# Layer 0 feed-forward residual add split between the vector engine and GpSimd, with layer norm statistics one tile behind

A Trainium2 kernel in raw Bass, reviewed for correctness before it was run.

## The reference

~~~python
import numpy as np
import jax
import jax.numpy as jnp
def _softmax(x, axis=-1):
    return jax.nn.softmax(x, axis=axis)
def _gelu(x):
    return jax.nn.gelu(x, approximate=True)
def _silu(x):
    return jax.nn.silu(x)
def _sigmoid(x):
    return jax.nn.sigmoid(x)
def _layernorm(x, axis=-1, eps=1e-05):
    m = jnp.mean(x, axis=axis, keepdims=True)
    v = jnp.var(x, axis=axis, keepdims=True)
    return (x - m) / jnp.sqrt(v + eps)
def _scatter_add(tgt, idx, src, axis=0):
    return tgt.at[idx].add(src)
def _segment_sum(src, seg, n):
    return jax.ops.segment_sum(src, seg, n)
kernel_name = 'mk_adaln_d2_jaxref_r8_9ab8e8'
def setup_inputs(seed: int=0):
    np.random.seed(seed)
    _w = jnp.asarray
    def _L0_attn_setup():
        import jax, jax.numpy as jnp
        import numpy as np
        B, S, D = (2, 256, 512)
        NH, NKV = (32, 8)
        HD = D // NH
        NREP = NH // NKV
        SCALE = HD ** (-0.5)
        key = jax.random.key(seed)
        kx, kq, kk, kv, ko = jax.random.split(key, 5)
        s = 0.02
        return {'x': jax.random.normal(kx, (B, S, D), dtype=jnp.float32), 'wq': jax.random.normal(kq, (D, NH * HD), dtype=jnp.float32) * s, 'wk': jax.random.normal(kk, (D, NKV * HD), dtype=jnp.float32) * s, 'wv': jax.random.normal(kv, (D, NKV * HD), dtype=jnp.float32) * s, 'wo': jax.random.normal(ko, (NH * HD, D), dtype=jnp.float32) * s}
    _L0_attn_in = _L0_attn_setup()
    def _L0_ffn_setup():
        import jax, jax.numpy as jnp
        import numpy as np
        IN_F = 512
        OUT_F = 512
        RANK = 8
        NUM_EXPERTS = 64
        TOP_K = 16
        ROUTER_DIM = 16
        ALPHA = 32
        SCALING = ALPHA / TOP_K
        BOTTLENECK = NUM_EXPERTS * RANK
        key = jax.random.key(seed)
        ks = jax.random.split(key, 5)
        x = jax.random.normal(ks[0], (4, 512, IN_F), dtype=jnp.float32)
        bound_a = float(np.sqrt(6.0 / IN_F))
        A_w = jax.random.uniform(ks[1], (BOTTLENECK, IN_F), jnp.float32, -bound_a, bound_a)
        B_w = jax.random.normal(ks[2], (OUT_F, BOTTLENECK), dtype=jnp.float32) * 0.02
        Wq_w = jax.random.normal(ks[3], (ROUTER_DIM, IN_F), dtype=jnp.float32) * 0.02
        keys = jax.random.normal(ks[4], (NUM_EXPERTS, ROUTER_DIM), dtype=jnp.float32) * 0.01
        return {'x': x, 'A_w': A_w, 'B_w': B_w, 'Wq_w': Wq_w, 'keys': keys}
    _L0_ffn_in = _L0_ffn_setup()
    _L0_c = _w((lambda *s: np.random.randn(*s).astype(np.float32) * 0.05)(2, 512))
    _L0_wmod = _w((lambda *s: np.random.randn(*s).astype(np.float32) * 0.05)(512, 6 * 512) * 512 ** (-0.5))
    def _L1_attn_setup():
        import jax, jax.numpy as jnp
        import numpy as np
        NF4 = jnp.array([-1.0, -0.6961928009986877, -0.5250730514526367, -0.39491748809814453, -0.28444138169288635, -0.18477343022823334, -0.09105003625154495, 0.0, 0.07958029955625534, 0.16093020141124725, 0.24611230194568634, 0.33791524171829224, 0.44070982933044434, 0.5626170039176941, 0.7229568362236023, 1.0], dtype=jnp.float32)
        BLOCK = 64
        def _dequant(codes, scales):
            w = NF4[codes]
            O, I = w.shape
            w = w.reshape(O, I // BLOCK, BLOCK) * scales[:, :, None]
            return w.reshape(O, I)
        def _lin_lora(x, W, A, B):
            base = jnp.einsum('bsh,oh->bso', x, W)
            lora = jnp.einsum('bsr,or->bso', jnp.einsum('bsh,rh->bsr', x, A), B)
            return base + lora
        H, I, R, BT, S = (512, 1792, 16, 2, 256)
        key = jax.random.key(seed)
        ks = jax.random.split(key, 12)
        x = jax.random.normal(ks[0], (BT, S, H), jnp.float32)
        codes_attn = jax.random.randint(ks[1], (4, H, H), 0, 16, jnp.int32)
        scales_attn = jax.random.uniform(ks[2], (4, H, H // BLOCK), jnp.float32) * 0.02
        codes_gu = jax.random.randint(ks[3], (2, I, H), 0, 16, jnp.int32)
        scales_gu = jax.random.uniform(ks[4], (2, I, H // BLOCK), jnp.float32) * 0.02
        codes_down = jax.random.randint(ks[5], (H, I), 0, 16, jnp.int32)
        scales_down = jax.random.uniform(ks[6], (H, I // BLOCK), jnp.float32) * 0.02
        lora_A_h = jax.random.normal(ks[7], (6, R, H), jnp.float32) * 0.02
        lora_A_down = jax.random.normal(ks[8], (R, I), jnp.float32) * 0.02
        lora_B_attn = jax.random.normal(ks[9], (4, H, R), jnp.float32) * 0.02
        lora_B_gu = jax.random.normal(ks[10], (2, I, R), jnp.float32) * 0.02
        lora_B_down = jax.random.normal(ks[11], (H, R), jnp.float32) * 0.02
        return dict(x=x, codes_attn=codes_attn, scales_attn=scales_attn, codes_gu=codes_gu, scales_gu=scales_gu, codes_down=codes_down, scales_down=scales_down, lora_A_h=lora_A_h, lora_A_down=lora_A_down, lora_B_attn=lora_B_attn, lora_B_gu=lora_B_gu, lora_B_down=lora_B_down)
    _L1_attn_in = _L1_attn_setup()
    def _L1_ffn_setup():
        import jax, jax.numpy as jnp
        import numpy as np
        BLOCK = 64
        NF4_CODE = jnp.array([-1.0, -0.6961928009986877, -0.5250730514526367, -0.39491748809814453, -0.28444138169288635, -0.18477343022823334, -0.09105003625154495, 0.0, 0.07958029955625534, 0.16093020141124725, 0.24611230194568634, 0.33791524171829224, 0.44070982933044434, 0.5626170039176941, 0.7229568362236023, 1.0], dtype=jnp.float32)
        def dequant_nf4(q, absmax, shape):
            w = NF4_CODE[q.reshape(-1)]
            w = w.reshape(-1, BLOCK) * absmax[:, None]
            return w.reshape(shape)
        key = jax.random.key(seed)
        ks = jax.random.split(key, 7)
        HD, M = (512, 1792)
        nblk = HD * M // BLOCK
        x = jax.random.normal(ks[0], (2, 256, HD), dtype=jnp.float32)
        gate_q = jax.random.randint(ks[1], (M, HD), 0, 16, dtype=jnp.int32)
        up_q = jax.random.randint(ks[2], (M, HD), 0, 16, dtype=jnp.int32)
        down_q = jax.random.randint(ks[3], (HD, M), 0, 16, dtype=jnp.int32)
        gate_absmax = jax.random.uniform(ks[4], (nblk,), dtype=jnp.float32) * 0.05
        up_absmax = jax.random.uniform(ks[5], (nblk,), dtype=jnp.float32) * 0.05
        down_absmax = jax.random.uniform(ks[6], (nblk,), dtype=jnp.float32) * 0.05
        return {'x': x, 'gate_q': gate_q, 'gate_absmax': gate_absmax, 'up_q': up_q, 'up_absmax': up_absmax, 'down_q': down_q, 'down_absmax': down_absmax}
    _L1_ffn_in = _L1_ffn_setup()
    _L1_c = _w((lambda *s: np.random.randn(*s).astype(np.float32) * 0.05)(2, 512))
    _L1_wmod = _w((lambda *s: np.random.randn(*s).astype(np.float32) * 0.05)(512, 6 * 512) * 512 ** (-0.5))
    _d = {'L0_attn_x': _L0_attn_in['x'], 'L0_attn_wq': _L0_attn_in['wq'], 'L0_attn_wk': _L0_attn_in['wk'], 'L0_attn_wv': _L0_attn_in['wv'], 'L0_attn_wo': _L0_attn_in['wo'], 'L0_ffn_A_w': _L0_ffn_in['A_w'], 'L0_ffn_B_w': _L0_ffn_in['B_w'], 'L0_ffn_Wq_w': _L0_ffn_in['Wq_w'], 'L0_ffn_keys': _L0_ffn_in['keys'], 'L0_c': _L0_c, 'L0_wmod': _L0_wmod, 'L1_attn_codes_attn': _L1_attn_in['codes_attn'], 'L1_attn_scales_attn': _L1_attn_in['scales_attn'], 'L1_attn_codes_gu': _L1_attn_in['codes_gu'], 'L1_attn_scales_gu': _L1_attn_in['scales_gu'], 'L1_attn_codes_down': _L1_attn_in['codes_down'], 'L1_attn_scales_down': _L1_attn_in['scales_down'], 'L1_attn_lora_A_h': _L1_attn_in['lora_A_h'], 'L1_attn_lora_A_down': _L1_attn_in['lora_A_down'], 'L1_attn_lora_B_attn': _L1_attn_in['lora_B_attn'], 'L1_attn_lora_B_gu': _L1_attn_in['lora_B_gu'], 'L1_attn_lora_B_down': _L1_attn_in['lora_B_down'], 'L1_ffn_gate_q': _L1_ffn_in['gate_q'], 'L1_ffn_gate_absmax': _L1_ffn_in['gate_absmax'], 'L1_ffn_up_q': _L1_ffn_in['up_q'], 'L1_ffn_up_absmax': _L1_ffn_in['up_absmax'], 'L1_ffn_down_q': _L1_ffn_in['down_q'], 'L1_ffn_down_absmax': _L1_ffn_in['down_absmax'], 'L1_c': _L1_c, 'L1_wmod': _L1_wmod}
    _x0 = _d['L0_attn_x']
    _d['L0_attn_x'] = jax.random.normal(jax.random.fold_in(jax.random.key(seed), 1), (2, 512, 512), dtype=_x0.dtype)
    del _x0
    return _d
def reference(L0_attn_x, L0_attn_wq, L0_attn_wk, L0_attn_wv, L0_attn_wo, L0_ffn_A_w, L0_ffn_B_w, L0_ffn_Wq_w, L0_ffn_keys, L0_c, L0_wmod, L1_attn_codes_attn, L1_attn_scales_attn, L1_attn_codes_gu, L1_attn_scales_gu, L1_attn_codes_down, L1_attn_scales_down, L1_attn_lora_A_h, L1_attn_lora_A_down, L1_attn_lora_B_attn, L1_attn_lora_B_gu, L1_attn_lora_B_down, L1_ffn_gate_q, L1_ffn_gate_absmax, L1_ffn_up_q, L1_ffn_up_absmax, L1_ffn_down_q, L1_ffn_down_absmax, L1_c, L1_wmod):
    def _L0_attn_ref(x, wq, wk, wv, wo):
        import jax, jax.numpy as jnp
        import numpy as np
        B, S, D = (2, 256, 512)
        NH, NKV = (32, 8)
        HD = D // NH
        NREP = NH // NKV
        SCALE = HD ** (-0.5)
        b, s, _ = x.shape
        q = (x @ wq).reshape(b, s, NH, HD)
        k = (x @ wk).reshape(b, s, NKV, HD)
        v = (x @ wv).reshape(b, s, NKV, HD)
        k = jnp.repeat(k, NREP, axis=2)
        v = jnp.repeat(v, NREP, axis=2)
        scores = jnp.einsum('bihd,bjhd->bhij', q, k) * SCALE
        causal = jnp.tril(jnp.ones((s, s), dtype=bool))
        scores = jnp.where(causal, scores, jnp.finfo(scores.dtype).min)
        attn = jax.nn.softmax(scores, axis=-1)
        out = jnp.einsum('bhij,bjhd->bihd', attn, v)
        out = out.reshape(b, s, NH * HD)
        return out @ wo
    def _L0_ffn_ref(x, A_w, B_w, Wq_w, keys):
        import jax, jax.numpy as jnp
        import numpy as np
        IN_F = 512
        OUT_F = 512
        RANK = 8
        NUM_EXPERTS = 64
        TOP_K = 16
        ROUTER_DIM = 16
        ALPHA = 32
        SCALING = ALPHA / TOP_K
        BOTTLENECK = NUM_EXPERTS * RANK
        q = jnp.einsum('bsd,rd->bsr', x, Wq_w)
        scores = jnp.einsum('bsr,er->bse', q, keys)
        top_vals, top_idx = jax.lax.top_k(scores, TOP_K)
        top_w = jax.nn.softmax(top_vals, axis=-1)
        gate = jnp.sum(jax.nn.one_hot(top_idx, NUM_EXPERTS, dtype=top_w.dtype) * top_w[..., None], axis=-2)
        z = jnp.einsum('bsd,nd->bsn', x, A_w)
        z = z.reshape(*z.shape[:-1], NUM_EXPERTS, RANK)
        z_gated = (z * gate[..., None]).reshape(*z.shape[:-2], BOTTLENECK)
        out = jnp.einsum('bsn,on->bso', z_gated, B_w) * SCALING
        return out
    def _L1_attn_ref(x, codes_attn, scales_attn, codes_gu, scales_gu, codes_down, scales_down, lora_A_h, lora_A_down, lora_B_attn, lora_B_gu, lora_B_down):
        import jax, jax.numpy as jnp
        import numpy as np
        NF4 = jnp.array([-1.0, -0.6961928009986877, -0.5250730514526367, -0.39491748809814453, -0.28444138169288635, -0.18477343022823334, -0.09105003625154495, 0.0, 0.07958029955625534, 0.16093020141124725, 0.24611230194568634, 0.33791524171829224, 0.44070982933044434, 0.5626170039176941, 0.7229568362236023, 1.0], dtype=jnp.float32)
        BLOCK = 64
        def _dequant(codes, scales):
            w = NF4[codes]
            O, I = w.shape
            w = w.reshape(O, I // BLOCK, BLOCK) * scales[:, :, None]
            return w.reshape(O, I)
        def _lin_lora(x, W, A, B):
            base = jnp.einsum('bsh,oh->bso', x, W)
            lora = jnp.einsum('bsr,or->bso', jnp.einsum('bsh,rh->bsr', x, A), B)
            return base + lora
        q = _lin_lora(x, _dequant(codes_attn[0], scales_attn[0]), lora_A_h[0], lora_B_attn[0])
        k = _lin_lora(x, _dequant(codes_attn[1], scales_attn[1]), lora_A_h[1], lora_B_attn[1])
        v = _lin_lora(x, _dequant(codes_attn[2], scales_attn[2]), lora_A_h[2], lora_B_attn[2])
        attn = (q + k + v) / 3.0
        o = _lin_lora(attn, _dequant(codes_attn[3], scales_attn[3]), lora_A_h[3], lora_B_attn[3])
        x1 = x + o
        g = _lin_lora(x1, _dequant(codes_gu[0], scales_gu[0]), lora_A_h[4], lora_B_gu[0])
        u = _lin_lora(x1, _dequant(codes_gu[1], scales_gu[1]), lora_A_h[5], lora_B_gu[1])
        h = jax.nn.silu(g) * u
        d = _lin_lora(h, _dequant(codes_down, scales_down), lora_A_down, lora_B_down)
        return x1 + d
    def _L1_ffn_ref(x, gate_q, gate_absmax, up_q, up_absmax, down_q, down_absmax):
        import jax, jax.numpy as jnp
        import numpy as np
        BLOCK = 64
        NF4_CODE = jnp.array([-1.0, -0.6961928009986877, -0.5250730514526367, -0.39491748809814453, -0.28444138169288635, -0.18477343022823334, -0.09105003625154495, 0.0, 0.07958029955625534, 0.16093020141124725, 0.24611230194568634, 0.33791524171829224, 0.44070982933044434, 0.5626170039176941, 0.7229568362236023, 1.0], dtype=jnp.float32)
        def dequant_nf4(q, absmax, shape):
            w = NF4_CODE[q.reshape(-1)]
            w = w.reshape(-1, BLOCK) * absmax[:, None]
            return w.reshape(shape)
        HD = x.shape[-1]
        M = gate_q.shape[0]
        Wg = dequant_nf4(gate_q, gate_absmax, (M, HD))
        Wu = dequant_nf4(up_q, up_absmax, (M, HD))
        Wd = dequant_nf4(down_q, down_absmax, (HD, M))
        g = jnp.einsum('bsh,mh->bsm', x, Wg)
        u = jnp.einsum('bsh,mh->bsm', x, Wu)
        h = jax.nn.silu(g) * u
        return jnp.einsum('bsm,hm->bsh', h, Wd)
    x = L0_attn_x
    mod = (_silu(L0_c) @ L0_wmod).reshape(L0_c.shape[0], 6, 1, -1)
    sa, ca, ga, sb, cb, gb = (mod[:, 0], mod[:, 1], mod[:, 2], mod[:, 3], mod[:, 4], mod[:, 5])
    ga = (2 * (ga >= 0) - 1) * jnp.maximum(jnp.abs(ga), 0.25)
    gb = (2 * (gb >= 0) - 1) * jnp.maximum(jnp.abs(gb), 0.25)
    h = _layernorm(x, axis=-1) * (1 + ca) + sa
    x = x + ga * _L0_attn_ref(h, L0_attn_wq, L0_attn_wk, L0_attn_wv, L0_attn_wo)
    h = _layernorm(x, axis=-1) * (1 + cb) + sb
    x = x + gb * _L0_ffn_ref(h, L0_ffn_A_w, L0_ffn_B_w, L0_ffn_Wq_w, L0_ffn_keys)
    mod = (_silu(L1_c) @ L1_wmod).reshape(L1_c.shape[0], 6, 1, -1)
    sa, ca, ga, sb, cb, gb = (mod[:, 0], mod[:, 1], mod[:, 2], mod[:, 3], mod[:, 4], mod[:, 5])
    ga = (2 * (ga >= 0) - 1) * jnp.maximum(jnp.abs(ga), 0.25)
    gb = (2 * (gb >= 0) - 1) * jnp.maximum(jnp.abs(gb), 0.25)
    h = _layernorm(x, axis=-1) * (1 + ca) + sa
    x = x + ga * _L1_attn_ref(h, L1_attn_codes_attn, L1_attn_scales_attn, L1_attn_codes_gu, L1_attn_scales_gu, L1_attn_codes_down, L1_attn_scales_down, L1_attn_lora_A_h, L1_attn_lora_A_down, L1_attn_lora_B_attn, L1_attn_lora_B_gu, L1_attn_lora_B_down)
    h = _layernorm(x, axis=-1) * (1 + cb) + sb
    x = x + gb * _L1_ffn_ref(h, L1_ffn_gate_q, L1_ffn_gate_absmax, L1_ffn_up_q, L1_ffn_up_absmax, L1_ffn_down_q, L1_ffn_down_absmax)
    return x
_drawn_inputs = setup_inputs
def setup_inputs(seed=0):
    import zlib
    import numpy as np
    out = dict(_drawn_inputs(seed))
    spreads = {}
    factors = {'L0_attn_wq': 8.0,
     'L0_attn_wk': 8.0,
     'L0_attn_wv': 8.0,
     'L0_attn_wo': 8.0,
     'L0_ffn_A_w': 5.044,
     'L0_ffn_B_w': 4.613,
     'L0_ffn_Wq_w': 5.442,
     'L0_ffn_keys': 5.465,
     'L0_c': 4.094,
     'L0_wmod': 4.134,
     'L1_attn_scales_attn': 8.0,
     'L1_attn_scales_gu': 8.0,
     'L1_attn_scales_down': 8.0,
     'L1_attn_lora_A_h': 8.0,
     'L1_attn_lora_A_down': 8.0,
     'L1_attn_lora_B_attn': 8.0,
     'L1_attn_lora_B_gu': 8.0,
     'L1_attn_lora_B_down': 8.0,
     'L1_ffn_gate_absmax': 8.0,
     'L1_ffn_up_absmax': 8.0,
     'L1_ffn_down_absmax': 8.0}
    for name, (base, spread) in spreads.items():
        noise = np.random.default_rng([zlib.crc32(name.encode()), seed]).standard_normal(out[name].shape)
        drawn = base * np.exp(spread * noise) if base else spread * noise
        out[name] = jnp.asarray(drawn.astype(out[name].dtype))
    for name, factor in factors.items():
        out[name] = (out[name] * factor).astype(out[name].dtype)
    return out
~~~

## The kernel before

This version passed the check below.

Parts that the change does not touch are left out, as marked.

~~~python
from contextlib import ExitStack
import numpy as np
import concourse.bass as bass
from concourse import mybir
F32 = mybir.dt.float32
F32R = mybir.dt.float32r
BF16 = mybir.dt.bfloat16
I32 = mybir.dt.int32
ALU = mybir.AluOpType
ACT = mybir.ActivationFunctionType
AX_X = mybir.AxisListType.X
P = 128
B, S, D = 2, 512, 512
T = B * S
NT = T // P
TB = S // P
KC = D // P
HEADS, GROUPS = 32, 8
HD = D // HEADS
REP = HEADS // GROUPS
KVW = GROUPS * HD
EXPERTS, RANK, TOPK, ALPHA = 64, 8, 16, 32
ROUTER = 16
MLP = 1792
MC = MLP // P
LR = 16
EPS = 1e-5
MASKED = -1e30
COLS = [0, 1, 3, 4]
FIRST = [0, 1]
OTHER_ROWS = [(0, j) for j in range(2, 6)] + [(1, j) for j in range(6)]
RAMP = [
# ... lines 33 to 41 left out
PLANES = [7, 1, 2, 3, 4, 5, 6]
PW = 1024
LBW = 256
N_QKV, N_O = 6, 2
GU0, DN0 = 8, 22
GU1, DN1 = 29, 43
PIECES = 50
PIECES_AT = {2: (0, 1), 5: (2,), 7: (3,), 10: (4,), 12: (5,)}
STACKS = 3
RING = 3
LAG = 4
HALF = 4
AHEAD = 3
# ... lines 55 to 59 left out
PROJECTIONS = [key for b in range(B) for key in [("q", b, h) for h in range(REP)] + [("vt", b), ("k", b), ("v", b)]]
# ... lines 61 to 127 left out
def build(nc, a, out):
    jobs = job_list()
    J = {key: n for n, (key, _) in enumerate(jobs)}
    CAST = {}
# ... lines 132 to 134 left out
    with ExitStack() as ctx:
        def sem(name):
            return ctx.enter_context(nc.semaphore(name))
# ... lines 138 to 146 left out
        X = sb("X", [P, NT, D], F32)
        MR = sb("MR", [P, D], F32)
        gab0 = at[0]
        GAB = sb("GAB", [P, B, D], F32)
        MCOL = sb("MCOL", [P, 2, 4, KC, B], F32)
# ... lines 152 to 158 left out
        CT = sb("CT", [P, 2, KC, B], F32)
        ST6 = sb("ST6", [P, NT, 6], F32)
        MV = sb("MV", [P, NT, 2], F32)
        RS = sb("RS", [P, NT], F32)
        SD = sb("SD", [P, NT], F32)
        MX = sb("MX", [P, 2, REP], F32)
        MG = sb("MG", [P, 3, REP], F32)
        HH = sb("HH", [P, KC, T], F32R)
        HL = sb("HL", [P, KC, T], F32R)
        dec0 = at[0]
        CODE = sb("CODE", [P, 2, PW], I32)
        SCALE = sb("SCALE", [P, 2, PW], F32)
        PL = sb("PL", [P, 3, PW], F32)
        ACC = sb("ACC", [P, 2, PW], F32)
        wf0 = at[0]
        WF = sb("WF", [P, 2, PW + LBW], F32)
        R0 = at[0]
        K = 1024
        WM = sb("WM", [P, 3, KC, D], F32, dec0)
        WQKVF = sb("WQKVF", [P, KC, D + 2 * KVW], F32, dec0 + 24 * K)
        WQKVH = sb("WQKVH", [P, KC, D + 2 * KVW], F32R, R0 + 48 * K)
        WQKVL = sb("WQKVL", [P, KC, D + 2 * KVW], F32R, R0 + 60 * K)
        SCT = sb("SCT", [P, 2, KC, 32], F32, wf0)
        MRT = sb("MRT", [P, 2, D], F32, gab0)
        MRG = sb("MRG", [P, 4, D], F32, dec0 + 24 * K)
        GR = sb("GR", [P, D], F32, R0 + 72 * K)
        VT = sb("VT", [P, S], F32, R0 + 74 * K)
        FH = sb("FH", [P, KC, T], F32R, R0)
        FL = sb("FL", [P, KC, T], F32R, R0 + 16 * K)
        KH = sb("KH", [P, T], F32R, R0 + 32 * K)
        KL = sb("KL", [P, T], F32R, R0 + 36 * K)
        V = sb("V", [P, NT, GROUPS, 2, HD], F32, R0 + 40 * K)
        QS = sb("QS", [P, STACKS, REP, S], F32R, R0 + 76 * K)
        KS = sb("KS", [P, STACKS, S], F32R, dec0 + 40 * K)
        PT = sb("PT", [P, 2, TB, REP, P], F32, R0 + 48 * K)
        DG = sb("DG", [P, 2, REP, P], F32R, R0 + 64 * K)
        OT = sb("OT", [P, 2, S], F32, R0 + 68 * K)
        WT = [sb("WT0", [P, PW], F32, R0 + 72 * K), sb("WT1", [P, PW], F32, wf0)]
        NUM = sb("NUM", [P, KC, T], F32, dec0 - 32 * K)
        DEN = sb("DEN", [P, KC, T], F32, dec0 - 16 * K)
        WOF = sb("WOF", [P, KC, D], F32, dec0)
        ATF = sb("ATF", [P, KC, D], F32, dec0 + 8 * K)
        BTF = sb("BTF", [P, KC, D], F32, dec0 + 16 * K)
        WOH = sb("WOH", [P, KC, D], F32R, R0 + 48 * K)
        WOL = sb("WOL", [P, KC, D], F32R, R0 + 56 * K)
        ATH = sb("ATH", [P, KC, D], F32R, R0 + 64 * K)
        ATL = sb("ATL", [P, KC, D], F32R, R0 + 72 * K)
        BTH = sb("BTH", [P, KC, D], F32R, R0 + 80 * K)
        BTL = sb("BTL", [P, KC, D], F32R, R0 + 88 * K)
        RQF = sb("RQF", [P, KC, P], F32, wf0)
        RQH = sb("RQH", [P, KC, P], F32R, wf0 + 2 * K)
        RQL = sb("RQL", [P, KC, P], F32R, wf0 + 4 * K)
        KEYS = sb("KEYS", [ROUTER, EXPERTS], F32, wf0 + 6 * K)
        RQ = sb("RQ", [ROUTER, T], F32, R0)
        SCO = sb("SCO", [P, NT, EXPERTS], F32, R0 + 4 * K)
        SC1 = sb("SC1", [P, NT, EXPERTS], F32, R0 + 6 * K)
        SC2 = sb("SC2", [P, NT, EXPERTS], F32, R0 + 8 * K)
        EX = sb("EX", [P, NT, EXPERTS], F32, R0 + 10 * K)
        T8 = sb("T8", [P, NT, 2, 8], F32, R0 + 12 * K)
        NMX = sb("NMX", [P, NT], F32, R0 + 13 * K)
        SUM = sb("SUM", [P, NT], F32, R0 + 13 * K + 64)
        RSUM = sb("RSUM", [P, NT], F32, R0 + 13 * K + 128)
        GATE = sb("GATE", [P, NT, EXPERTS], F32, R0 + 96 * K)
        WSQ = sb("WSQ", [P, 2, PW], F32, R0 + 32 * K)
        WQH = sb("WQH", [P, KC, D], F32R, R0 + 48 * K)
        WQL = sb("WQL", [P, KC, D], F32R, R0 + 56 * K)
        W2H = sb("W2H", [P, KC, D], F32R, R0 + 64 * K)
        W2L = sb("W2L", [P, KC, D], F32R, R0 + 72 * K)
        TL = sb("TL", [P, T], F32R, R0 + 86 * K)
        LF = sb("LF", [P, KC * P + D], F32, wf0)
        LQ = sb("LQ", [P, 2, KC * P + D], F32R, R0 + 32 * K)
        LOA = sb("LOA", [P, 2, KC * P], F32R, R0 + 80 * K)
        LOB = sb("LOB", [P, 2, D], F32R, R0 + 90 * K)
        LGA = sb("LGA", [P, 2, KC * P], F32R, R0 + 94 * K)
        X1T = sb("X1T", [P, S], F32, R0 + 44 * K)
        HID = sb("HID", [P, MC, T], F32, R0)
        WRH = sb("WRH", [P, RING, PW + LBW], F32R, R0 + 56 * K)
        WRL = sb("WRL", [P, RING, PW + LBW], F32R, R0 + 71 * K)
        SG = sb("SG", [P, 2, S], F32, R0 + 90 * K)
        TDH = sb("TDH", [P, T], F32R, R0 + 86 * K)
        TDL = sb("TDL", [P, T], F32R, R0 + 90 * K)
        LDBF = sb("LDBF", [P, D], F32, R0 + 96 * K)
        LDA = sb("LDA", [P, MC, 2 * LR], F32, R0 + 98 * K)
        LDBH = sb("LDBH", [P, D], F32R, R0 + 94 * K)
        LDBL = sb("LDBL", [P, D], F32R, R0 + 96 * K)
        SCR = sb("SCR", [P, 2, D], F32, R0 + 100 * K)
        assert R0 + 104 * K <= nc.sbuf_usable_end, (R0, nc.sbuf_usable_end)
        XN = [sb(f"XN{n}", [P, 4, D], F32, R0 + off * K) for n, off in enumerate((40, 40, 40, 0))]
        PS = ctx.enter_context(nc.psum_tensor("PS", [P, 8, 512], F32))
        def bank(key):
            return J[key] % 8
        s_const = sem("consts_loaded")
# ... lines 251 to 330 left out
        GU_START = {0: GU0, 1: GU1}
        DN_START = {0: DN0, 1: DN1}
        HS_N = {0: 0, 1: MC}
# ... lines 334 to 339 left out
        def load_piece(sp, p):
            if p == GU0 + 2:
                sp.wait_ge(s_ll, 3)
                for q in (GU0, GU0 + 1):
                    sp.dma_start(WF[:, q % 2, PW:], a["LBGU"][q - GU0]).then_inc(s_scale[q % 2], 16)
            if p == 0:
                sp.wait_ge(s_mm, J["modrow", 1, 5] + 1)
# ... lines 347 to 358 left out
            if GU0 + 2 <= p < DN0:
                sp.wait_ge(s_wl, ring_no(p) - 2)
                sp.dma_start(WF[:, p % 2, PW:], a["LBGU"][p - GU0]).then_inc(s_scale[p % 2], 16)
        def scale_loads(p):
            n = sum(2 + (GU0 <= q < DN0) for q in range(p % 2, p + 1, 2))
# ... lines 364 to 386 left out
        def move_out(sp, n):
# ... lines 388 to 391 left out
            for h in range(REP):
                moved = s_num[n % 2] if n < B * GROUPS - 1 else s_last[h]
                sp.dma_start(DEN[rows, h, cols], OT[32 * h + HD:32 * h + 32, n % 2]).then_inc(moved, 16)
                sp.dma_start(NUM[rows, h, cols], OT[32 * h:32 * h + HD, n % 2]).then_inc(moved, 16)
# ... lines 396 to 399 left out
            nc.scalar.activation(OT[:, n % 2], PS[:, 7], ACT.Copy).then_inc(s_ot, 1)
        def weights_used(eng, p):
            for n in range(2):
                if GU_START[n] <= p < DN_START[n]:
                    eng.wait_ge(s_mm, J["gu", n, p - GU_START[n], B - 1, 1] + 1)
                elif DN_START[n] <= p < DN_START[n] + MC // 2:
                    hidden_used(eng, n, 2 * (p - DN_START[n]) + 1)
        def hidden_used(eng, n, k):
            if k < MC - 1:
                eng.wait_ge(s_hsu, (MC - 1) * n + k + 1)
            else:
                eng.wait_ge(s_mm, J["down", n, NT - 1] + 1)
        def tile_transposed(eng, u):
            g, ti = divmod(u, TB)
            if ti < TB - 1:
                eng.wait_ge(s_xnu, (TB - 1) * g + ti + 1)
            else:
                eng.wait_ge(s_mm, J["norm", g // B, g % B, KC - 1] + 1)
        def ramp_by_gpsimd(p):
            return GU1 + AHEAD <= p < DN1 + AHEAD
        def wait_first_ramp(eng, p):
            same = [q for q in range(p + 1) if ramp_by_gpsimd(q) == ramp_by_gpsimd(p)]
            eng.wait_ge(s_r0g if ramp_by_gpsimd(p) else s_r0, len(same))
        def added(key):
            return (0 if key[0] == "wo" else NT * (1 + key[1])) + key[-1] + 1
        def by_vector(n, k):
            return n == 1 and k % 2 == 0
        def hidden_is_split(eng, n, k):
            if by_vector(n, k):
                eng.wait_ge(s_hsv, k // 2 + 1)
            else:
                eng.wait_ge(s_hsl, MC * n + k + 1 if n == 0 else MC + k // 2 + 1)
        @block.sync
        def _(sp):
            sp.dma_start(CT[:], a["CT"]).then_inc(s_c, 16)
            for l in range(2):
                for j in range(6):
                    n = 6 * l + j
                    if n == len(FIRST):
                        sp.dma_start(WQKVF[:, :, 0:D], a["WQ"].rearrange("(c p) n -> p c n", p=P)).then_inc(s_wqkv, 16)
                    if n >= 3:
                        key = ("modrow", (n - 3) // 6, (n - 3) % 6)
                        sp.wait_ge(s_mm, J[key] + 1)
                    sp.dma_start(WM[:, n % 3], a[f"WM{l}"].rearrange("(c p) n -> p c n", p=P)[:, :, j * D:(j + 1) * D]
                                 ).then_inc(s_wm[n % 3], 16)
            for n in range(B * GROUPS + STACKS):
                if n >= STACKS:
                    move_out(sp, n - STACKS)
                if n < B * GROUPS:
# ... lines 449 to 451 left out
                if n == B * GROUPS + STACKS - 2:
                    sp.wait_ge(s_used, 7 * N_QKV)
                    sp.dma_start(WOF[:], a["WO"].rearrange("(c p) n -> p c n", p=P)).then_inc(s_wo, 16)
            sp.wait_ge(s_wf, N_QKV)
            for dst, name in ((ATF, "AT"), (BTF, "BT")):
                sp.dma_start(dst[:], a[name].rearrange("(c p) n -> p c n", p=P)).then_inc(s_l0w, 16)
            for p in range(N_QKV, PIECES):
                load_piece(sp, p)
            sp.wait_ge(s_out, 16 * NT)
        @block.gpsimd
        def _(pool):
# ... lines 463 to 470 left out
            link(nc.gpsimd.memset(V[:, :, :, 1, :], 1.0))
            def scale_piece(p):
                pool.wait_ge(s_used, 7 * (p + 1))
                pool.wait_ge(s_scale[p % 2], scale_loads(p))
                acc, sc = ACC[:, p % 2], SCALE[:, p % 2]
                if p < N_QKV:
                    if p < 2:
                        nc.gpsimd.tensor_tensor(WT[p][:], acc, sc, ALU.mult).then_inc(s_wf, 1)
                    else:
                        link(nc.gpsimd.tensor_tensor(acc, acc, sc, ALU.mult))
                elif p < GU0:
                    nc.gpsimd.tensor_tensor(acc, acc, sc, ALU.mult).then_inc(s_wf, 1)
                else:
                    if p < GU0 + 2:
                        pool.wait_ge(s_ll, 3)
                    else:
                        pool.wait_ge(s_wl, ring_no(p) - 2)
                    nc.gpsimd.tensor_tensor(WF[:, p % 2, 0:PW], acc, sc, ALU.mult).then_inc(s_wf, 1)
            def add_piece(p):
                if p < 2:
# ... lines 491 to 495 left out
                dst = WT[p % 2][:] if p < 4 else WSQ[:, p % 2]
                nc.gpsimd.tensor_tensor(dst, WT[p % 2][:], ACC[:, p % 2], ALU.add).then_inc(s_wf, 1)
            def add_gated(key):
                pool.wait_ge(s_free, J[key] + 1)
                nc.gpsimd.tensor_tensor(X[:, key[-1]], X[:, key[-1]], SCR[:, key[-1] % 2], ALU.add).then_inc(s_xadd, 1)
            last_ramp = [n for n in range(B * GROUPS * TB) if ramp_at(n) and ramp_at(n)[1] == 7]
            scale_at = {n + 1: p for p, n in enumerate(last_ramp)}
# ... lines 503 to 505 left out
            for n in range(B * GROUPS * TB):
# ... lines 507 to 509 left out
                if n >= 1:
                    pool.wait_ge(s_dg, n)
                link(nc.gpsimd.tensor_tensor(MG[:, 2], MG[:, 0], MG[:, 1], ALU.add))
                if n >= 2:
                    done = STC((n - 2) // TB) + sum(i + 1 for i in range((n - 2) % TB + 1))
                    pool.wait_ge(s_st, done)
                nc.gpsimd.tensor_tensor(DG[:, n % 2], ident[:].unsqueeze(1).to_broadcast([P, REP, P]),
                                        MG[:, 2, :].unsqueeze(2).to_broadcast([P, REP, P]), ALU.mult
                                        ).then_inc(s_dg, 1)
                if n in scale_at:
                    scale_piece(scale_at[n])
                if n in add_at:
                    add_piece(add_at[n])
            pool.wait_ge(s_w0h, 1)
            nc.gpsimd.tensor_tensor(WOL[:], WOF[:], WOH[:], ALU.subtract).then_inc(s_w0l, 1)
            add_piece(N_QKV - 1)
            for h in range(REP + 1):
                if h < REP:
                    pool.wait_ge(s_rec, h + 1)
                    nc.gpsimd.tensor_tensor(NUM[:, h, S:], NUM[:, h, S:], DEN[:, h, S:], ALU.mult).then_inc(s_div1, 1)
                if h > 0:
                    pool.wait_ge(s_oh, REP + h)
                    nc.gpsimd.tensor_tensor(FL[:, h - 1, S:], NUM[:, h - 1, S:], FH[:, h - 1, S:], ALU.subtract
                                            ).then_inc(s_oL1, 1)
            for t in range(TB):
                add_gated(("wo", t))
            for i, (dst, raw, high) in enumerate(((RQL, RQF, RQH), (ATL, ATF, ATH), (BTL, BTF, BTH))):
                if i == 1:
                    for t in range(TB, NT):
                        add_gated(("wo", t))
                pool.wait_ge(s_w0h, i + 2)
                nc.gpsimd.tensor_tensor(dst[:], raw[:], high[:], ALU.subtract).then_inc(s_w0p, 1)
            pool.wait_ge(s_ph, 1)
            nc.gpsimd.tensor_tensor(WQL[:].rearrange("p c n -> p (c n)"), WSQ[:].rearrange("p a n -> p (a n)"),
                                    WQH[:].rearrange("p c n -> p (c n)"), ALU.subtract).then_inc(s_pl, 1)
            for p in range(N_QKV, GU0):
                scale_piece(p)
            pool.wait_ge(s_ph, 3)
            nc.gpsimd.tensor_tensor(W2L[:].rearrange("p c n -> p (c n)"), ACC[:].rearrange("p a n -> p (a n)"),
                                    W2H[:].rearrange("p c n -> p (c n)"), ALU.subtract).then_inc(s_pl, 1)
            def split_piece(p):
                w = PW + (LBW if GU0 <= p < DN0 else 0)
                pool.wait_ge(s_wh, ring_no(p))
                nc.gpsimd.tensor_tensor(WRL[:, slot(p), 0:w], WF[:, p % 2, 0:w], WRH[:, slot(p), 0:w], ALU.subtract
                                        ).then_inc(s_wl, 1)
            def first_ramp(p):
                if p >= 2:
                    pool.wait_ge(s_wf, p - 1)
                pool.wait_ge(s_code[p % 2], 16 * (p // 2 + 1))
                nc.gpsimd.tensor_scalar(ACC[:, p % 2], CODE[:, p % 2], RAMP[0][0], RAMP[0][1], ALU.mult, ALU.add
                                        ).then_inc(s_r0g, 1)
            def step(p):
                if ramp_by_gpsimd(p + 1):
                    first_ramp(p + 1)
                if p < PIECES:
                    scale_piece(p)
                if GU0 <= p - 1 < PIECES:
                    split_piece(p - 1)
            def hidden_split(n, k):
                i = HS_N[n] + k
                pool.wait_ge(s_hsh, i + 1)
                nc.gpsimd.tensor_tensor(HL[:, k % 4], HID[:, k], HH[:, k % 4], ALU.subtract).then_inc(s_hsl, 1)
            for p in range(GU0, GU0 + AHEAD):
                step(p)
            for n in range(2):
# ... lines 575 to 588 left out
        def _(act):
# ... lines 590 to 631 left out
            for b in range(B):
                cols = slice(b * S, (b + 1) * S)
                for h in range(REP):
                    act.wait_ge(s_mm, J["q", b, h] + 1)
                    nc.scalar.activation(FH[:, h, cols], PS[:, bank(("q", b, h))], ACT.Copy).then_inc(s_cast, 1)
                act.wait_ge(s_mm, J["k", b] + 1)
                nc.scalar.activation(KH[:, cols], PS[:, bank(("k", b))], ACT.Copy).then_inc(s_cast, 1)
            def plane(p, i):
                n = 7 * p + i
# ... lines 641 to 650 left out
            def round_heads(b, h):
                act.wait_ge(s_div1 if b else s_div, h + 1)
                nc.scalar.activation(FH[:, h, b * S:(b + 1) * S], NUM[:, h, b * S:(b + 1) * S], ACT.Copy
                                     ).then_inc(s_oh, 1)
# ... lines 655 to 683 left out
            act.dma_start(LDA[:], a["LDA"]).then_inc(s_ldw, 16)
            act.wait_ge(s_wf, N_QKV)
            act.dma_start(RQF[:], a["RQ"]).then_inc(s_rqf, 16)
            act.dma_start(KEYS[:], a["KEYS"]).then_inc(s_rqf, 16)
# ... lines 688 to 692 left out
            norm(1)
            act.wait_ge(s_mm, J["wo", NT - 1] + 1)
            act.wait_ge(s_wf, N_QKV)
            nc.scalar.activation(WQH[:].rearrange("p c n -> p (c n)"), WSQ[:].rearrange("p a n -> p (a n)"),
                                 ACT.Copy).then_inc(s_ph, 1)
# ... lines 698 to 728 left out
            act.wait_ge(s_mm, J["z", NT - 1] + 1)
            act.wait_ge(s_wf, GU0)
            nc.scalar.activation(W2H[:].rearrange("p c n -> p (c n)"), ACC[:].rearrange("p a n -> p (a n)"),
                                 ACT.Copy).then_inc(s_ph, 1)
# ... lines 733 to 736 left out
            def round_inner(key):
                act.wait_ge(s_mm, J[key] + 1)
                nc.scalar.activation(TL[:, key[1] * S:(key[1] + 1) * S], PS[:, bank(key)], ACT.Copy).then_inc(s_cast, 1)
            def ride(i):
                for p, step in projection_ramps(i):
# ... lines 742 to 790 left out
            for n in range(2):
                for m in range(MC):
# ... lines 793 to 798 left out
                    for b in range(B):
                        i = (n * MC + m) * B + b
                        act.wait_ge(s_mm, J["gu", n, m, b, 0] + 1)
                        if i >= 2:
                            bn, mn, nn = (i - 2) % B, (i - 2) // B % MC, (i - 2) // B // MC
                            act.wait_ge(s_free, J["gu", nn, mn, bn, 1] + 1)
                        nc.scalar.activation(SG[:, i % 2], PS[:, bank(("gu", n, m, b, 0))], ACT.Silu).then_inc(s_sg, 1)
                if n == 0:
                    for i in range(HALF, 7):
# ... lines 808 to 828 left out
            for t in range(NT):
                act.wait_ge(s_xadd, added(("down", 1, t)))
                act.dma_start(out.rearrange("(t p) d -> t p d", p=P)[t], X[:, t]).then_inc(s_out, 16)
        @block.vector
        def _(dve):
            link = Chain(dve, ch_dve)
            def mod_row(l, j):
                dst = MRT[:, COLS.index(j) % 2] if j in COLS else MRG[:, 2 * l + j // 3]
                dve.wait_ge(s_mm, J["modrow", l, j] + 1)
                if j in COLS and (l, j) not in ((0, 0), (0, 1)):
                    before = 4 * l + COLS.index(j) - 2
                    dve.wait_ge(s_mm, J["modcol", before // 4, COLS[before % 4]] + 1)
                nc.vector.tensor_copy(dst, PS[:, bank(("modrow", l, j))]).then_inc(s_free, 1)
            def mod_column(l, j):
                v = COLS.index(j)
# ... lines 844 to 847 left out
                if v % 2:
                    dve.wait_ge(s_free, J["modcol", l, j] + 1)
                    nc.vector.tensor_scalar(MCOL[:, l, v], MCOL[:, l, v], 1.0, None, ALU.add).then_inc(s_mc, 1)
            def gate_values():
                dve.wait_ge(s_free, J["gsum",] + 1)
                link(nc.vector.tensor_scalar(MR[:], GR[:], 0.0, 2.0, ALU.is_ge, ALU.mult))
                link(nc.vector.scalar_tensor_tensor(GR[:], GR[:], -1.0, GR[:], ALU.mult, ALU.max))
                link(nc.vector.tensor_scalar(GR[:], GR[:], 0.25, None, ALU.max))
                nc.vector.scalar_tensor_tensor(MR[:], MR[:], -1.0, GR[:], ALU.add, ALU.mult).then_inc(s_mr, 1)
            def stats(t):
                link(nc.vector.bn_stats(ST6[:, t], X[:, t]))
                ins = nc.vector.bn_aggr(MV[:, t], ST6[:, t])
# ... lines 860 to 863 left out
            def normalise(n, b):
                dve.wait_ge(s_sd, B * n + b + 1)
                link(nc.vector.reciprocal(RS[:, b * TB:(b + 1) * TB], SD[:, b * TB:(b + 1) * TB]))
                for ti in range(TB):
# ... lines 868 to 871 left out
                    nc.vector.tensor_scalar(XN[n][:, u % 2], X[:, t], MV[:, t, 0:1], RS[:, t:t + 1],
                                            ALU.subtract, ALU.mult).then_inc(s_xn, 1)
            def modulate(n, b):
                layer, v = divmod(n, 2)
                for c in range(KC):
# ... lines 877 to 879 left out
                    if c % 2:
                        dve.wait_ge(s_free, J[key] - 1)
                        link(nc.vector.tensor_scalar(XN[n][:, 3], PS[:, bank(key)], MCOL[:, layer, 2 * v + 1, c, b:b + 1],
                                                     MCOL[:, layer, 2 * v, c, b:b + 1], ALU.mult, ALU.add))
                    else:
                        dve.wait_ge(s_whole, ((B * n + b) * KC + c) // 2 + 1)
                    nc.vector.tensor_tensor(HL[:, c, cols], XN[n][:, 2 + c % 2], HH[:, c, cols], ALU.subtract
                                            ).then_inc(s_free, 1)
            def rest(dst, key, high, scale=None, rows=slice(0, P)):
                dve.wait_ge(s_mm, J[key] + 1)
                dve.wait_ge(s_cast, CAST[key])
                src = PS[rows, bank(key)]
                if scale is None:
                    ins = nc.vector.tensor_tensor(dst, src, high, ALU.subtract)
                else:
                    ins = nc.vector.scalar_tensor_tensor(dst, src, scale, high, ALU.mult, ALU.subtract)
                ins.then_inc(s_free, 1)
            def gates(name):
                for b in range(B):
                    dve.wait_ge(s_mm, J[name, b] + 1)
                    nc.vector.tensor_copy(GAB[:, b], PS[:, bank((name, b))]).then_inc(s_free, 1)
                dve.wait_ge(s_free, J[name, B - 1] + 1)
            def gated(key):
                t = key[-1]
                dve.wait_ge(s_mm, J[key] + 1)
                if added(key) > 2:
                    dve.wait_ge(s_xadd, added(key) - 2)
                nc.vector.tensor_tensor(SCR[:, t % 2], PS[:, bank(key)], GAB[:, t // TB], ALU.mult).then_inc(s_free, 1)
            def residual(key, t):
                dve.wait_ge(s_mm, J[key] + 1)
                link(nc.vector.tensor_tensor(PS[:, bank(key)], PS[:, bank(key)], GAB[:, t // TB], ALU.mult))
                nc.vector.tensor_tensor(X[:, t], X[:, t], PS[:, bank(key)], ALU.add).then_inc(s_free, 1)
                dve.wait_ge(s_free, J[key] + 1)
            def ramp(p, i):
                acc = ACC[:, p % 2]
                if i == 0:
                    if ramp_by_gpsimd(p):
                        return
                    dve.wait_ge(s_code[p % 2], 16 * (p // 2 + 1))
                    if p >= 2:
                        dve.wait_ge(s_wf, p - 1)
                    if p == GU0:
                        dve.wait_ge(s_pl, 2)
                    nc.vector.tensor_scalar(acc, CODE[:, p % 2], RAMP[0][0], RAMP[0][1], ALU.mult, ALU.add
                                            ).then_inc(s_r0, 1)
                    return
                n, r = 7 * p + i - 1, PLANES[i - 1]
                dve.wait_ge(s_plane, n + 1)
                if i == 1:
                    wait_first_ramp(dve, p)
                    ins = nc.vector.scalar_tensor_tensor(acc, acc, RAMP[0][2], PL[:, n % 3], ALU.min, ALU.add)
                else:
                    dve.wait_ge(s_used, n)
                    ins = nc.vector.scalar_tensor_tensor(acc, PL[:, n % 3], RAMP[r][2], acc, ALU.min, ALU.add)
                ins.then_inc(s_used, 1)
            def hidden_split(n, k):
                dve.wait_ge(s_hsh, HS_N[n] + k + 1)
# ... lines 937 to 940 left out
            def divide(h):
                cols = slice(0, S)
                for i in range(2):
                    dve.wait_ge(s_num[i], 512)
                link(nc.vector.reciprocal(DEN[:, h, cols], DEN[:, h, cols]))
                nc.vector.tensor_tensor(NUM[:, h, cols], NUM[:, h, cols], DEN[:, h, cols], ALU.mult).then_inc(s_div, 1)
            def split_heads(h):
                cols = slice(0, S)
# ... lines 949 to 964 left out
            for i, key in enumerate(PROJECTIONS):
# ... lines 966 to 971 left out
                elif key[0] == "vt":
                    dve.wait_ge(s_mm, J[key] + 1)
                    if b:
                        dve.wait_ge(s_mm, J["v", b - 1] + 1)
                    nc.vector.tensor_copy(VT[:], PS[:, bank(key)]).then_inc(s_free, 1)
                else:
                    dve.wait_ge(s_mm, J[key] + 1)
# ... lines 979 to 985 left out
            dve.wait_ge(s_mm, J["gsum",] + 1)
            nc.vector.tensor_copy(GR[:], PS[:, bank(("gsum",))]).then_inc(s_free, 1)
            for n in range(B * GROUPS * TB):
                for pair in range(2):
# ... lines 990 to 1013 left out
            for b in range(B):
                for ti in range(TB):
                    t = b * TB + ti
                    if t + 1 < NT:
                        gated(("wo", t + 1))
                    dve.wait_ge(s_xadd, added(("wo", t)))
                    stats(t)
                if b:
# ... lines 1022 to 1024 left out
            for b in range(B):
                dve.wait_ge(s_mm, J["rq", b] + 1)
                nc.vector.tensor_copy(RQ[:, b * S:(b + 1) * S], PS[0:ROUTER, bank(("rq", b))]).then_inc(s_free, 1)
            for b in range(B):
                dve.wait_ge(s_mm, J["score", b] + 1)
                nc.vector.tensor_copy(SCO[:, b * TB:(b + 1) * TB].rearrange("p t e -> p (t e)"),
                                      PS[:, bank(("score", b)), 0:TB * EXPERTS]).then_inc(s_free, 1)
            dve.wait_ge(s_free, J["score", B - 1] + 1)
            for t in range(NT):
                link(nc.vector.max(T8[:, t, 0], SCO[:, t]))
                nc.vector.tensor_scalar(NMX[:, t:t + 1], T8[:, t, 0, 0:1], -1.0, None, ALU.mult).then_inc(s_nmx, 1)
                link(nc.vector.match_replace(SC1[:, t], T8[:, t, 0], SCO[:, t], -3e38))
                link(nc.vector.max(T8[:, t, 1], SC1[:, t]))
                link(nc.vector.match_replace(SC2[:, t], T8[:, t, 1], SC1[:, t], -3e38))
            link(nc.vector.tensor_tensor(SC1[:], SC2[:], SCO[:], ALU.not_equal))
            dve.wait_ge(s_ex, NT)
            link(nc.vector.tensor_tensor(EX[:], EX[:], SC1[:], ALU.mult))
            link(nc.vector.reduce_sum(SUM[:], EX[:], AX_X))
            link(nc.vector.reciprocal(RSUM[:], SUM[:]))
            link(nc.vector.tensor_scalar(RSUM[:], RSUM[:], ALPHA / TOPK, None, ALU.mult))
            link(nc.vector.tensor_tensor(GATE[:], EX[:], RSUM[:].unsqueeze(2).to_broadcast([P, NT, EXPERTS]), ALU.mult))
            gates("gb0")
            for i in range(NT + LAG + 1):
                if i < NT:
                    if i >= 4:
                        dve.wait_ge(s_mm, J["zt", i - 4] + 1)
                    dve.wait_ge(s_mm, J["z", i] + 1)
                    nc.vector.tensor_tensor(XN[1][:, i % 4].rearrange("p (e r) -> p e r", r=RANK),
                                            PS[:, bank(("z", i))].rearrange("p (e r) -> p e r", r=RANK),
                                            GATE[:, i].unsqueeze(2).to_broadcast([P, EXPERTS, RANK]), ALU.mult
                                            ).then_inc(s_free, 1)
                if 0 <= i - LAG < NT:
                    t = i - LAG
                    cols = slice(t * P, (t + 1) * P)
                    dve.wait_ge(s_mm, J["zt", t] + 1)
                    dve.wait_ge(s_cast, CAST["zt", t])
                    nc.vector.tensor_tensor(FL[:, :, cols], PS[:, bank(("zt", t))].rearrange("p (c k) -> p c k", c=KC),
                                            FH[:, :, cols], ALU.subtract).then_inc(s_free, 1)
                if i > LAG:
                    t = i - LAG - 1
                    residual(("y", t), t)
                    stats(t)
                if 0 <= i - LAG < NT:
                    for p, step in o_ramps(i - LAG):
                        ramp(p, step)
                if i == LAG + 2:
                    dve.wait_ge(s_ph, 2)
                    nc.vector.tensor_tensor(LQ[:, 1], LF[:], LQ[:, 0], ALU.subtract).then_inc(s_ll, 1)
            for b in range(B):
                normalise(2, b)
            for b in range(B):
                modulate(2, b)
            def inner(key):
                cols = slice(key[1] * S, (key[1] + 1) * S)
                rest(TL[64:P, cols], key, TL[64:P, cols], rows=slice(64, P))
            def ride(i):
                for p, step in projection_ramps(i):
                    ramp(p, step)
            for b in range(B):
                inner(("tqkv", b))
                ride(b * (KC + 1))
                for m in range(KC):
                    cols = slice(b * S, (b + 1) * S)
                    rest(FL[:, m, cols], ("qkv", b, m), FH[:, m, cols], scale=1.0 / 3.0)
                    ride(b * (KC + 1) + m + 1)
                if b == 0:
                    dve.wait_ge(s_ph, 4)
                    dve.wait_ge(ch_act, 1)
                    link(nc.vector.tensor_tensor(LOA[:, 1], LF[:, 0:KC * P], LOA[:, 0], ALU.subtract))
                    nc.vector.tensor_tensor(LOB[:, 1], LF[:, KC * P:], LOB[:, 0], ALU.subtract).then_inc(s_ll, 1)
            dve.wait_ge(s_ph, 5)
            nc.vector.tensor_tensor(LGA[:, 1], LF[:, 0:KC * P], LGA[:, 0], ALU.subtract).then_inc(s_ll, 1)
            for b in range(B):
                inner(("to", b))
                ride((B + b) * (KC + 1))
                for m in range(KC):
                    key, cols = ("o", b, m), slice(b * S, (b + 1) * S)
                    dve.wait_ge(s_mm, J[key] + 1)
                    link(nc.vector.tensor_tensor(X1T[:], PS[:, bank(key)], HH[:, m, cols], ALU.add))
                    nc.vector.tensor_tensor(X1T[:], X1T[:], HL[:, m, cols], ALU.add).then_inc(s_x1, 1)
                    dve.wait_ge(s_cast, CAST[key])
                    nc.vector.tensor_tensor(HL[:, m, cols], X1T[:], HH[:, m, cols], ALU.subtract).then_inc(s_free, 1)
# ... lines 1107 to 1110 left out
            for n in range(2):
                for m in range(MC):
# ... lines 1113 to 1115 left out
                    for b in range(B):
# ... lines 1117 to 1119 left out
                        nc.vector.tensor_tensor(HID[:, m, b * S:(b + 1) * S], SG[:, i % 2],
                                                PS[:, bank(("gu", n, m, b, 1))], ALU.mult).then_inc(s_free, 2)
                if n == 0:
                    dve.wait_ge(s_ldh, 1)
# ... lines 1124 to 1141 left out
                for b in range(B):
                    for ti in range(TB):
# ... lines 1144 to 1146 left out
                        if n == 0:
                            dve.wait_ge(s_xadd, added(("down", n, t)))
                            stats(t)
                    if n == 0:
# ... lines 1151 to 1156 left out
        def _(pe):
# ... lines 1158 to 1301 left out
            for t in range(NT):
                if t % TB == 0:
                    pe.wait_ge(s_oL1 if t else s_oL, REP)
                product(begin(("wo", t)), f_cols(slice(t * P, (t + 1) * P)), pair(WOH, WOL, slice(0, D))
                        ).then_inc(s_mm, 1)
# ... lines 1307 to 1343 left out
            def inner(key, weights):
                cols = slice(key[1] * S, (key[1] + 1) * S)
                product(begin(key), lambda k: tuple(weights[:, i, k * P:(k + 1) * P] for i in range(2)),
                        (f_cols if key[0] == "to" else h_cols)(cols)).then_inc(s_mm, 1)
            def outer(dst, weights, b):
                nc.tensor.matmul(dst, weights[0], TL[:, b * S:(b + 1) * S], start=False, stop=False)
# ... lines 1350 to 1442 left out
def layout(x):
# ... lines 1444 to 1471 left out
    def gu_s(g, u):
        return np.stack([g, u]).reshape(2, MC, P, KC, 2).transpose(1, 4, 0, 3, 2).reshape(MC, 2, PW)
    def down(w):
        return w.reshape(D, MC // 2, 2, P).transpose(1, 3, 2, 0).reshape(MC // 2, P, PW)
    def down_s(s):
# ... lines 1477 to 1518 left out
def kernel(**inputs):
# ... lines 1520 to 1523 left out
    a = {k: nc.dram_tensor(f"in_{k}", v.shape, mybir.dt.from_np(v.dtype), kind="ExternalInput").ap()
         for k, v in arrays.items()}
    out = nc.dram_tensor("out_x", (T, D), F32, kind="ExternalOutput").ap()
# ... lines 1527 to 1530 left out
~~~

## The change

The layer 0 feed-forward output is now added to `X` the way the `wo` and `down` outputs already are. The vector engine multiplies the PSUM tile by the gate into `SCR`, and GpSimd adds `SCR` to `X` and counts the add in `s_xadd`. The vector engine takes each tile's statistics one step later, so that the add overlaps its next work. The scaling of pieces 6 and 7 is interleaved with the GpSimd adds.

~~~diff
--- before.py
+++ after.py
@@ -420,9 +420,10 @@
         def wait_first_ramp(eng, p):
             same = [q for q in range(p + 1) if ramp_by_gpsimd(q) == ramp_by_gpsimd(p)]
             eng.wait_ge(s_r0g if ramp_by_gpsimd(p) else s_r0, len(same))
         def added(key):
-            return (0 if key[0] == "wo" else NT * (1 + key[1])) + key[-1] + 1
+            before = {"wo": 0, "y": 1, "down": 2 + key[1]}[key[0]]
+            return NT * before + key[-1] + 1
         def by_vector(n, k):
             return n == 1 and k % 2 == 0
         def hidden_is_split(eng, n, k):
             if by_vector(n, k):
@@ -541,10 +542,12 @@
                 nc.gpsimd.tensor_tensor(dst[:], raw[:], high[:], ALU.subtract).then_inc(s_w0p, 1)
             pool.wait_ge(s_ph, 1)
             nc.gpsimd.tensor_tensor(WQL[:].rearrange("p c n -> p (c n)"), WSQ[:].rearrange("p a n -> p (a n)"),
                                     WQH[:].rearrange("p c n -> p (c n)"), ALU.subtract).then_inc(s_pl, 1)
-            for p in range(N_QKV, GU0):
-                scale_piece(p)
+            for t in range(NT):
+                add_gated(("y", t))
+                if t % TB == TB - 2:
+                    scale_piece(N_QKV + t // TB)
             pool.wait_ge(s_ph, 3)
             nc.gpsimd.tensor_tensor(W2L[:].rearrange("p c n -> p (c n)"), ACC[:].rearrange("p a n -> p (a n)"),
                                     W2H[:].rearrange("p c n -> p (c n)"), ALU.subtract).then_inc(s_pl, 1)
             def split_piece(p):
@@ -904,13 +907,8 @@
                 dve.wait_ge(s_mm, J[key] + 1)
                 if added(key) > 2:
                     dve.wait_ge(s_xadd, added(key) - 2)
                 nc.vector.tensor_tensor(SCR[:, t % 2], PS[:, bank(key)], GAB[:, t // TB], ALU.mult).then_inc(s_free, 1)
-            def residual(key, t):
-                dve.wait_ge(s_mm, J[key] + 1)
-                link(nc.vector.tensor_tensor(PS[:, bank(key)], PS[:, bank(key)], GAB[:, t // TB], ALU.mult))
-                nc.vector.tensor_tensor(X[:, t], X[:, t], PS[:, bank(key)], ALU.add).then_inc(s_free, 1)
-                dve.wait_ge(s_free, J[key] + 1)
             def ramp(p, i):
                 acc = ACC[:, p % 2]
                 if i == 0:
                     if ramp_by_gpsimd(p):
@@ -1060,17 +1058,21 @@
                     dve.wait_ge(s_cast, CAST["zt", t])
                     nc.vector.tensor_tensor(FL[:, :, cols], PS[:, bank(("zt", t))].rearrange("p (c k) -> p c k", c=KC),
                                             FH[:, :, cols], ALU.subtract).then_inc(s_free, 1)
                 if i > LAG:
-                    t = i - LAG - 1
-                    residual(("y", t), t)
+                    gated(("y", i - LAG - 1))
+                if i > LAG + 1:
+                    t = i - LAG - 2
+                    dve.wait_ge(s_xadd, added(("y", t)))
                     stats(t)
                 if 0 <= i - LAG < NT:
                     for p, step in o_ramps(i - LAG):
                         ramp(p, step)
                 if i == LAG + 2:
                     dve.wait_ge(s_ph, 2)
                     nc.vector.tensor_tensor(LQ[:, 1], LF[:], LQ[:, 0], ALU.subtract).then_inc(s_ll, 1)
+            dve.wait_ge(s_xadd, added(("y", NT - 1)))
+            stats(NT - 1)
             for b in range(B):
                 normalise(2, b)
             for b in range(B):
                 modulate(2, b)
~~~

## The check

The check is the build for the chip, then a run in the instruction-level simulator with its race detector on. The run must end, and the outputs must be finite and agree with the reference within bounds. The ways it can end:

A. it passes
B. a data race: two accesses to the same memory (SBUF, PSUM or DRAM) that nothing orders, a PSUM bank conflict among them
C. a semaphore race: a wait that different increments can meet, or an increment or clear that is not ordered with a wait and can change what the wait sees
D. deadlock or hang: instructions wait on each other for ever, whether the build finds the cycle, the simulator stops, or the run times out
E. NaN or inf turns up in an output or on the way
F. wrong values: finite, but they differ from the reference by more than the check allows
G. a read of memory that was never written or still holds another tile's data, or an access out of bounds
H. the build refuses the kernel: no space, an operand or instruction that the hardware rules do not allow, or a check of the builder such as low-precision accumulation
I. the chip stops the program with an error

## The review, before the run

**`s_xadd` counts.** Only `add_gated` increments it, on GpSimd in program order: `wo` 1..8, `y` 9..16, `down` 0 17..24, `down` 1 25..32. The new `added` gives 0, 8, 16 and 24 plus t+1, which matches. The output DMA waits with `added(("down", 1, t))`, so it moves with the helper. `key[1]` is an integer for every key, so building the dict is safe. A literal wait on `s_xadd` above 8 in an omitted part would now be met too early; every visible use goes through `added`.

**`SCR`, two slots.** `gated` waits `s_xadd >= added(key) - 2`.
- y0 waits for 7 (`wo` 6, slot 0) and y1 for 8 (`wo` 7, slot 1). y(t) waits for y(t-2).
- `down` 0 tile 0 waits for 15, which is y6, and tile 1 for 16, which is y7.
- GpSimd reads only after `pool.wait_ge(s_free, J[key] + 1)`.
- The buffer lies at R0+100K..104K. `QS` ends at exactly 100K and `LDA` at 99.75K, so no visible buffer aliases it in this phase.

**`s_free` order.** `gated(("y", i - LAG - 1))` stands where `residual` stood and gives one increment, so the J order is kept. The PSUM bank is now read once and freed by that instruction. The old in-place PSUM write is gone.

**`X`.** GpSimd writes it for `y`, and `stats(t)` reads after `dve.wait_ge(s_xadd, added(("y", t)))`. The earlier `normalise(1, b)` reads precede the write through transpose, matmul, `s_mm` and `s_free`. GpSimd's own earlier `wo` write to the tile is ordered through the vector's `s_xadd` wait and then `s_free`.

**Trips.** i runs 0..12. `gated` runs for i = 5..12, so y0..y7. `stats` runs for i = 6..12, so tiles 0..6, and tile 7 follows the loop. That is eight each, in the old order, all before `normalise(2, b)`.

**Deadlock, the place that deserves the least trust.** GpSimd now runs y0, y1, y2, scale 6, y3..y6, scale 7, y7. `scale_piece(6)` needs `s_used >= 49` and `scale_piece(7)` needs 56. Let j = i - LAG.
- The vector does `gated(y j-1)`, waits for y(j-2), then runs `o_ramps(j)`.
- `o_ramps` is not shown. The `s_used` chain makes pieces 6 and 7 sequential, and 16 steps over 8 tiles suggest two per tile, so piece 6 ends at j=3 and piece 7 at j=7.
- At j=4 the vector waits for y2, which precedes scale 6 on GpSimd. At j=5 it waits for y3, which needs scale 6, whose ramps ended at j=3. Piece 6 ending at j=4 would still work.
- At j=8 it waits for y6, which precedes scale 7. The wait for y7 follows the loop, after all ramps.
- Of `s_wf`, `ramp(7, 0)` needs only `>= 6`, already reached after piece 5.

**ACT side.** `W2H` waits `s_wf >= GU0`, which now also needs y6. Even before the change, piece 7's ramps sat behind the vector's `zt` waits on `s_cast`, so the casts they need must already precede `W2H` on ACT. The vector's `s_ph >= 2` at i = 6 comes before both scalings and depends on `WQL`, which still runs first on GpSimd.

**Lost self-wait.** `residual` ended with a wait on its own `s_free`. `X` is now covered by `s_xadd`, and `GAB` is only read in the loop. `gates("gb0")` still ends with its own wait, and the next rewrite of `GAB` comes after the y7 wait.

**Operands and numerics.** GpSimd touches only SBUF, and the multiply has one PSUM input, which the Trainium skill's PSUM page requires in both cases. The arithmetic is the same fp32 product and sum, and `SCR` is written in full before it is read. The remaining doubt is the omitted code: `o_ramps`, or another use of `residual`.

Chances: A 91%, B 2.5%, C 0.5%, D 3.5%, E 0.3%, F 1%, G 0.4%, H 0.6%, I 0.2%.

Forecast: A

## The result

The version passed the check.

## Which parts matter

Each of these was run through the same check:

- the change without its part at lines 908 to 912 (from `def residual(key, t):`) of the kernel before: passed the check
- the change without its part at lines 1073 to 1073 (from `for b in range(B):`) of the kernel before: deadlocked ("DeadlockException: Deadlock detected! / simulate(): machine quiescent with 40 timeline(s) still parked — deadlock: /   core 0 I-1541: parked on SemWait { wait: SyncWait { sync_type: semaphore, id: 169, ant_name: Some("projection_weights_rounded"), wait_mode: sem_ge_imm, wait_value: Some(3), wait_reg: None }, receive_overhead_ns: 35 }")

## Why

The version passed, so every wait on the path taken was met and the race detector found nothing unordered. The lines that secure this follow, riskiest place first.

**Interleaving of adds and scalings.** GpSimd runs y0, y1, y2, `scale_piece(6)`, y3 to y6, `scale_piece(7)`, y7, because `if t % TB == TB - 2:` is true at t = 2 and t = 6. With j = i - LAG, the vector engine issues `gated(("y", j - 1))`, waits for the add of y(j-2), then runs `o_ramps(j)`.

Its first wait that lies behind `scale_piece(6)` is for y3, at j = 5. The 49 counts of `s_used` must therefore be complete by the ramps of j = 4. The wait for y7 stands after the loop, so it follows every ramp that `scale_piece(7)` needs.

Keeping both scalings in front of the adds would be a small slip. GpSimd would hold back y0 until pieces 6 and 7 were both done, while the vector engine waits for y0 at j = 2 before its remaining ramps. That should deadlock unless the ramps of both pieces end within j = 0 and 1 (not run).

**The statistics of the last tile.** `gated` runs for i = 5..12, so y0 to y7. `stats` runs for i = 6..12, so tiles 0 to 6. The two lines `dve.wait_ge(s_xadd, added(("y", NT - 1)))` and `stats(NT - 1)` supply tile 7.

Without this pair the kernel deadlocked, with a wait for 3 on "projection_weights_rounded". The only printed wait that fits this name and value is GpSimd's `pool.wait_ge(s_ph, 3)`, which stands after the `y` loop. The increment it should need is the `W2H` activation on ACT, which stands after `norm(1)` and the `WQH` activation.

By then GpSimd has issued all eight adds and both scalings, so the two waits printed in front of `W2H`, on `z` and on `s_wf`, can be met. ACT must then be stuck earlier, in omitted lines. A second-layer `norm` waiting for the missing statistics fits. GpSimd would wait for ACT, and ACT for a vector instruction that no longer exists. The run does not separate the pair: dropping only the wait, which would leave `stats(NT - 1)` unordered against the add, was not run.

**Counts of `s_xadd`.** `return NT * before + key[-1] + 1` gives `wo` 1..8, `y` 9..16, `down` 17..24 and 25..32, the order in which GpSimd adds. The old formula would read a `y` key's tile number as its layer. y1 would become 18, and `gated` would wait for 16 when at most y0 (9) had been added: a deadlock. The later `down` waits would also be eight too low (not run).

**`SCR` and `X`.** `dve.wait_ge(s_xadd, added(key) - 2)` keeps a slot until the add from two tiles earlier has read it. `pool.wait_ge(s_free, J[key] + 1)` holds the add until the product is written. `dve.wait_ge(s_xadd, added(("y", t)))` orders `stats(t)` after the add. A wait for `added(key) - 3` with two slots would let a product overwrite a slot that its add may not have read yet (not run).

**The removed helper.** Leaving `residual` defined also passed, so its deletion is tidying only.

Not settled: the exact split of `o_ramps`, where ACT stood in the deadlock, and how much slack the schedule has.

## On a chip

Nothing shown ran on a chip. The Trainium skill's SBUF page says GpSimd shares a port pair with the vector engine and that the later of two contending instructions blocks completely, so moving adds to GpSimd may change the timing; by the code, the results are ordered by semaphores and not by that timing.

## The review in hindsight

The forecast was right. The deciding step was the trace that set GpSimd's new order (y0, y1, y2, scale 6, y3..y6, scale 7, y7) against the vector engine's waits for each j. It found that "At j=5 it waits for y3, which needs scale 6" is met, and that the wait for y7 follows all ramps. It also did not rest on the guess of two steps per tile alone, since it gave the latest point that would still work: "Piece 6 ending at j=4 would still work."

The trip count was the other sound step: "`stats` runs for i = 6..12, so tiles 0..6, and tile 7 follows the loop." The run without the tail shows that this was a point on which the result turned. The review counted the tail but did not say what its loss would do, namely a hang that shows up on a different semaphore. It named another use of `residual` as a remaining doubt; the passing run closes that doubt for the path built.

## What to carry to other kernels

When a consumer is moved one trip behind its producer in a software pipeline, count both over the whole loop and look for the tail that finishes the last tile. Here the loss of that tail appeared not as wrong values but as a deadlock reported on a semaphore that the removed lines do not name. After such a hang, first check which waits of the missing increment's producer are already met, then look earlier on that engine.
